# A change to a kernel

A Trainium2 kernel in raw Bass. Each change is traced through the code before it is run; then its result is given, and at the end why.

## The inputs

From the reference program:

~~~python
kernel_name = 'mk_conv_preact_d4_conv_nhwc128_r2_9071e2'
~~~

The reference program's inputs, by name, type and shape:

~~~text
x: float32 [16, 48, 48, 64]
L0_conv_Wf: float32 [64, 132]
L0_conv_bf: float32 [132]
L0_conv_k0: float32 [3, 3, 1, 64]
L0_conv_k1: float32 [5, 5, 1, 64]
L0_conv_k2: float32 [7, 7, 1, 64]
L0_conv_Wh: float32 [64, 64]
L0_conv_bh: float32 [64]
L0_conv_gamma: float32 [64]
L0_conv_beta: float32 [64]
L0_conv_Wp: float32 [64, 64]
L0_conv_bp: float32 [64]
L1_conv_ln_w: float32 [64]
L1_conv_ln_b: float32 [64]
L1_conv_w1: float32 [512, 64]
L1_conv_w2: float32 [64, 256]
L2_conv_A_kernel: float32 [64, 7, 7]
L2_conv_B_kernel: float32 [64, 7, 7]
L2_conv_gate_A_kernel: float32 [64, 7, 7]
L2_conv_gate_B_kernel: float32 [64, 7, 7]
L2_conv_W_out: float32 [64, 64]
L2_conv_b_out: float32 [64]
L3_conv_kernel: float32 [3, 3, 64, 64]
L3_conv_bias: float32 [64]
L3_conv_offset_w: float32 [3, 3, 64, 18]
L3_conv_offset_b: float32 [18]
~~~

## The kernel

This version passes the check below. Parts that the changes do not touch are left out, as marked.

~~~python
import concourse.bass as bass
from concourse import mybir
from collections import namedtuple
from contextlib import ExitStack
FP32 = mybir.dt.float32
BF16 = mybir.dt.bfloat16
I32 = mybir.dt.int32
U32 = mybir.dt.uint32
ALU = mybir.AluOpType
ACT = mybir.ActivationFunctionType
AX = mybir.AxisListType
B, H, W, C = 16, 48, 48, 64
# ... lines 13 to 15 left out
NR = H // 2
# ... lines 17 to 38 left out
NI = 4
# ... lines 40 to 70 left out
class Tensors:
    def __init__(self, nc, ctx, ins, out):
        def sb(name, shape, dt=FP32):
            return ctx.enter_context(nc.sbuf_tensor(name, shape, dt))
# ... lines 75 to 112 left out
def phase_prep(nc, T):
    I = T.ins
    with ExitStack() as ctx:
        def sb(name, shape, dt=FP32):
            return ctx.enter_context(nc.sbuf_tensor(name, shape, dt))
        S = sems(nc, ctx, "p_load p_taps p_const p_dve p_pe p_zero p_pad p_toep p_iota")
# ... lines 119 to 335 left out
class GroupNorm:
    USES = 4 * NI
    def __init__(self, nc, ctx, T):
        def sb(name, shape):
            return ctx.enter_context(nc.sbuf_tensor("gn_" + name, shape, FP32))
# ... lines 341 to 348 left out
        self.S = sems(nc, ctx, "gn_squared gn_reduced gn_summed gn_var gn_std")
    def use(self, G, stage, m):
        return G * self.USES + stage * NI + m
# ... lines 352 to 384 left out
    def rows(self, ap, np_, tiles):
        return bc(ap[0:np_, :], [np_, tiles, C], 1)
# ... lines 387 to 400 left out
        last = nc.tensor.matmul(ps, lhs_of(off), rhs_of(off), start=(k == 0), stop=(off == reach))
    return last
class Stages:
    COUNT = 6
    def __init__(self, nc, ctx):
        self.sem = sems(nc, ctx, "stage").stage
# ... lines 407 to 410 left out
class StageA:
    STEPS = [12, 4, 4] + [12, 8, 7] * (NI - 1) + [8, 6, 6] + [1, 1, 1]
# ... lines 413 to 416 left out
        self.S = sems(nc, ctx, "a_x_in0 a_x_in1 a_used a_xn a_xt_full a_xt_free a_q_full a_c_full a_q_free a_c_free a_q_out0 a_q_out1")
# ... lines 418 to 429 left out
    def sp(self, sp, G, k):
        nc, T, S = self.nc, self.T, self.S
        k, p = divmod(k, 3)
        if p:
            return
        x_in, q_out = (S.a_x_in0, S.a_x_in1), (S.a_q_out0, S.a_q_out1)
        def load(m):
            pair_dma(nc, sp, self.xs[:, m % 2, :, :], self.xd, G * NI + m, x_in[m % 2], True)
        def store(m):
            sp.wait_ge(S.a_q_free, 16 * G + 4 * m + 4)
            pair_dma(nc, sp, self.qs[:, m % 2, :, :], self.qd, G * NI + m, q_out[m % 2], False)
        if k == 0:
            self.st.enter(sp, G, 0)
            for u in range(2):
                sp.dma_start(self.xs[W:PITCH, u, :, :].rearrange("p r c -> p (r c)"), T.zgap[:, 0:NR * C]).then_inc(x_in[u], 16)
            load(0)
            load(1)
        if 1 <= k <= 2:
            sp.wait_ge(S.a_used, NI * G + k)
            load(k + 1)
        if k >= 2:
            store(k - 2)
        if k == 5:
# ... lines 453 to 459 stand in the diff
        m = k - 1
        if k == 0 and p == 0:
            self.st.enter(act, G, 0)
# ... lines 463 to 468 stand in the diff
                ps = self.pst[g % 2]
                nc.scalar.activation(self.xt[:, 4 * g:4 * g + 4, :], ps, ACT.Copy)
                for h in (0, PITCH):
# ... lines 472 to 479 stand in the diff
            for g in (0, 1) if p == 1 else (2, 3):
                act.wait_ge(S.a_q_full, 16 * G + 4 * m + g + 1)
# ... lines 482 to 487 stand in the diff
    def pe(self, pe, G, k):
        nc, T, S, gn = self.nc, self.T, self.S, self.gn
        k, p = divmod(k, 3)
        m = k - 1
        if k == 0 and p == 0:
            self.st.enter(pe, G, 0)
        if 1 <= k <= NI and p == 0:
            pe.wait_ge(S.a_xn, NI * G + m + 1)
            for g in range(6):
                upto(pe, S.a_xt_free, 24 * G + 6 * m + g - 1)
                for i in range(4):
                    last = nc.tensor.transpose(self.pst[g % 2][:, i, :], self.xn[:, m % 2, 4 * g + i, :], T.ident[0:PP, 0:PP])
                last.then_inc(S.a_xt_full, 1)
        if k < NI and p == 0:
            gn.pe_sum(pe, self.psn, PP, gn.use(G, 0, k))
        if 1 <= k <= NI and p:
            for g in (0, 1) if p == 1 else (2, 3):
                pe.wait_ge(S.a_xt_free, 24 * G + 6 * m + -(-(6 * g + 6) // 4))
                upto(pe, S.a_q_free, 16 * G + 4 * m + g)
                for i in range(6):
                    last = nc.tensor.matmul(self.psq[:, i, :], self.xt[:, 6 * g + i, :], T.wf[:, 0:C + 4], start=True, stop=True)
                last.then_inc(S.a_q_full, 1)
                if g < 3:
                    pe.wait_ge(S.a_xt_free, 24 * G + 6 * m + 2 * g + 2)
                    upto(pe, S.a_c_free, 12 * G + 3 * m + g)
                    for i in range(8):
                        last = nc.tensor.matmul(self.psc[:, i, :], self.xm[:, 8 * g + i, :], T.wf[:, C + 4:2 * C + 4], start=True, stop=True)
                    last.then_inc(S.a_c_full, 1)
        if k == NI and p == 2:
            pe.wait_ge(S.a_q_full, 16 * (G + 1))
            self.st.leave(pe)
    def dve(self, dve, link, G, k):
        nc, T, S, gn, v = self.nc, self.T, self.S, self.gn, self.nc.vector
        x_in = (S.a_x_in0, S.a_x_in1)
        k, p = divmod(k, 3)
        m = k - 1
        i = gn.use(G, 0, min(k, NI - 1))
        if k == 0 and p == 0:
            self.st.enter(dve, G, 0)
            v.memset(self.xn[:, :, :, C:C + 1], 1.0)
            v.memset(self.xm[:, :, W:PITCH], 0.0)
            v.memset(T.R[:, 0:C, :, 0:R0], 0.0)
            v.memset(T.R[:, 0:C, :, R0 + NR:R0 + NR + 2], 0.0)
        if k < NI and p == 0:
            dve.wait_ge(x_in[k % 2], 80 * G + 16 + 32 * (k // 2 + 1))
            gn.dve_sums(dve, PP, self.xs[:, k % 2, :, :], self.sq[:, :, :], i)
            gn.dve_var(dve, link, self.psn, PP, i)
        if 1 <= k <= NI and p:
            for g in (0, 1) if p == 1 else (2,):
                dve.wait_ge(S.a_c_full, 12 * G + 3 * m + g + 1)
                dst = T.R[:, 0:C, m, R0 + 8 * g:R0 + 8 * g + 8].rearrange("p c r -> p r c")
                v.tensor_copy(dst, self.psc).then_inc(S.a_c_free, 1)
        if k < NI and p == 2:
            gn.dve_scale(dve, link, PP, i)
            xu = self.xn[:, k % 2, :, 0:C]
            v.tensor_tensor(xu, self.xs[:, k % 2, :, :], gn.rows(gn.a, PP, NR), ALU.mult).then_inc(S.a_used, 1)
            dve.wait_ge(S.a_used, NI * G + k + 1)
            v.tensor_tensor(xu, xu, gn.rows(gn.d, PP, NR), ALU.add).then_inc(S.a_xn, 1)
        if k == NI and p == 2:
            dve.wait_ge(S.a_c_free, 12 * (G + 1))
            self.st.leave(dve)
class StageB:
    STEPS = [8] * 19
# ... lines 551 to 554 left out
        self.S = sems(nc, ctx, "b_t00 b_t01 b_t10 b_t11 b_t20 b_t21 b_gap b_halo b_c0 b_c1 b_c2 b_g0 b_g1 b_g2 b_mir b_acc b_mean b_ctx b_gt")
        S = self.S
# ... lines 557 to 567 left out
    def sp(self, sp, G, k):
        nc, T, S = self.nc, self.T, self.S
        def load(l, q):
            for hi in range(2):
                src = bass.AP(T.zl0.tensor, T.zl0.offset + ORG + PITCH * (1 - hi) - (W - 1) + BASE0[l] * PITCH + 4 * q * ZL0,
                              [[1, W], [ZL0, 4], [1, LB[l]]])
                dst = halves(self.tt[:, q % 2, OB[l]:OB[l] + 4 * LB[l]])[hi].rearrange("p (c t) -> p c t", c=4)
                sp.dma_start(dst, src).then_inc(self.t_in[l][q % 2], 16)
        if k == 0:
            self.st.enter(sp, G, 1)
            n = 2 * (OB[2] + 4 * LB[2])
            sp.dma_start(self.tt[W:PITCH, :, :].rearrange("p k t -> p (k t)"), T.zgap[:, 0:n]).then_inc(S.b_gap, 16)
            for q in range(2):
                for l in range(3):
                    load(l, q)
        for l in range(3):
            q = k + 1 - l
            if 2 <= q < 16:
                sp.wait_ge(self.full[l], 16 * G + q - 1)
                load(l, q)
        if k == 18:
            self.st.leave(sp)
    def pe(self, pe, G, k):
        nc, T, S = self.nc, self.T, self.S
        mid = slice(R0, R0 + NR)
# ... lines 593 to 610 left out
                    if l == 0:
                        return T.R[:, 4 * q + c, :, R0 + off:R0 + off + NR]
                    src = self.b1[:, q % 4, :, :] if l == 1 else self.b2[:, q % 3, :, :]
                    return src[:, NI * c:NI * c + NI, R0 + off:R0 + off + NR]
                last = conv_mms(nc, self.ps[l][:, NI * c:NI * c + NI, :], lhs, rhs, RD0[l])
            last.then_inc(self.full[l], 1)
        q = k - 2
        if 0 <= q < 16:
            upto(pe, S.b_acc, 16 * G + q - 1)
            nc.tensor.matmul(self.psm[q % 2], T.mirror[:, :], self.b2[:, q % 3, :, mid], start=True, stop=True).then_inc(S.b_mir, 1)
        if k == 18:
            pe.wait_ge(S.b_mean, 16 * (G + 1))
            for b in range(NI):
                last = nc.tensor.matmul(self.psg[:, b:b + 1], self.csum[:, :, b], T.onesp[:, 0:1], start=True, stop=True)
# ... lines 625 to 631 stand in the diff
            self.st.enter(act, G, 1)
        for l in range(3):
            q = k - l
            if not 0 <= q < 16:
                continue
            act.wait_ge(self.full[l], 16 * G + q + 1)
            if l == 0:
                upto(act, S.b_acc, 16 * G + q - 3)
                dst = self.b1[:, q % 4, :, mid]
            elif l == 1:
                upto(act, S.b_mir, 16 * G + q - 2)
                dst = self.b2[:, q % 3, :, mid]
            else:
# ... lines 645 to 650 stand in the diff
            act.wait_ge(S.b_gt, G + 1)
            self.st.leave(act)
    def dve(self, dve, link, G, k):
        nc, T, S, v = self.nc, self.T, self.S, self.nc.vector
        mid = slice(R0, R0 + NR)
        if k == 0:
            self.st.enter(dve, G, 1)
            for t in (self.b1, self.b2):
                v.memset(t[:, :, :, 0:R0], 0.0)
                last = v.memset(t[:, :, :, R0 + NR:NR + 4], 0.0)
            last.then_inc(S.b_halo, 1)
        q = k - 3
        if 0 <= q < 16:
            rc = T.R[:, 4 * q:4 * q + 4, :, mid]
            four = [PP, 4, NI, NR]
            def quad(t):
                return t.rearrange("p (c b) r -> p c b r", c=4)
            gate = [bc(T.R[:, C + 1 + l, :, mid], four, 1) for l in range(3)]
            x1, x3, pm = quad(self.b1[:, q % 4, :, mid]), quad(self.b3[:, q % 2, :, :]), quad(self.psm[q % 2])
            dve.wait_ge(S.b_g2, 16 * G + q + 1)
            v.tensor_reduce(self.csum[:, 4 * q:4 * q + 4, :].rearrange("p c b -> p (c b)"), self.b3[:, q % 2, :, :], AX.X, ALU.add).then_inc(S.b_mean, 1)
            link(v.tensor_tensor(rc, x1, gate[0], ALU.mult))
            dve.wait_ge(S.b_mir, 16 * G + q + 1)
            link(v.tensor_tensor(self.tmp[:, :, :, :], pm, gate[1], ALU.mult))
            link(v.tensor_tensor(rc, rc, self.tmp[:, :, :, :], ALU.add))
            link(v.tensor_tensor(self.tmp[:, :, :, :], x3, gate[2], ALU.mult))
            v.tensor_tensor(rc, rc, self.tmp[:, :, :, :], ALU.add).then_inc(S.b_acc, 1)
            dve.wait_ge(S.b_acc, 16 * G + q + 1)
        if k == 18:
            link(v.memset(T.R[:, C + 1, :, mid], 1.0))
            self.st.leave(dve)
class StageC:
    STEPS = [2, 8, 8, 4] + [8, 9, 12, 4] * (NI - 1) + [8, 1, 7, 1] + [1] * 4
# ... lines 684 to 687 left out
        self.S = sems(nc, ctx, "c_x_in0 c_x_in1 c_q_in0 c_q_in1 c_t_full c_t_free c_gw c_gwr c_m_full c_m_free c_xo c_sq c_var c_std c_aug c_x1 c_out0 c_out1")
# ... lines 689 to 708 left out
    def sp(self, sp, G, k):
        nc, T, S = self.nc, self.T, self.S
        k, p = divmod(k, 4)
        if p:
            return
        x_in, q_in, out = (S.c_x_in0, S.c_x_in1), (S.c_q_in0, S.c_q_in1), (S.c_out0, S.c_out1)
        def load_q(m):
            pair_dma(nc, sp, self.qs[:, m % 2, :, :], self.qd, G * NI + m, q_in[m % 2], True)
        def load_x(m):
            pair_dma(nc, sp, self.xs[:, m % 2, :, :], self.xd, G * NI + m, x_in[m % 2], True)
        if k == 0:
            self.st.enter(sp, G, 2)
            for u in range(2):
                for t, sem in ((self.qs, q_in), (self.xs, x_in)):
                    sp.dma_start(t[W:PITCH, u, :, :].rearrange("p r c -> p (r c)"), T.zgap[:, 0:NR * C]).then_inc(sem[u], 16)
            for u in range(2):
                load_q(u)
                load_x(u)
        if 1 <= k <= 2:
            sp.wait_ge(S.c_xo, NI * G + k)
            load_q(k + 1)
        if k >= 2:
            m = k - 2
            sp.wait_ge(S.c_x1, NI * G + m + 1)
            pair_dma(nc, sp, self.xs[:, m % 2, :, :], self.od, G * NI + m, out[m % 2], False)
            if m < 2:
                sp.wait_ge(out[m % 2], 64 * G + 32)
                load_x(m + 2)
        if k == 5:
            for u in range(2):
                sp.wait_ge(out[u], 64 * (G + 1))
            self.st.leave(sp)
    def pe(self, pe, G, k):
        nc, T, S = self.nc, self.T, self.S
# ... lines 743 to 764 left out
            for g in range(3):
                pe.wait_ge(S.c_t_free, 48 * G + t2 + 2 * g + 2)
                upto(pe, S.c_m_free, 24 * G + m2 + g - 1)
                for i in range(8):
                    last = nc.tensor.matmul(self.psm[(m2 + g) % 2][:, i, :], self.xt[:, 8 * g + i, :], T.wp[:, :], start=True, stop=True)
                last.then_inc(S.c_m_full, 1)
        if k < NI and p == 2:
            pe.wait_ge(S.c_gwr, NI * G + k + 1)
            for g in range(3):
                pe.wait_ge(S.c_t_free, 48 * G + t1 + 2 * g + 2)
                upto(pe, S.c_m_free, 24 * G + m1 + g - 1)
                for i in range(8):
                    last = nc.tensor.matmul(self.psm[(m1 + g) % 2][:, i, :], self.ct[:, 8 * g + i, :], T.wh[:, k % 2, :], start=True, stop=True)
                last.then_inc(S.c_m_full, 1)
# ... lines 779 to 798 stand in the diff
        if k < NI and p == 2:
            act.wait_ge(S.c_xo, NI * G + k + 1)
            nc.scalar.activation(self.sq[:, :, :], self.xo[:, u, :, 0:C], ACT.Square).then_inc(S.c_sq, 1)
        if k < NI and p == 3:
            act.wait_ge(S.c_var, NI * G + k + 1)
            nc.scalar.activation(self.rs[:, u, :], self.s2[:, u, :], ACT.Sqrt).then_inc(S.c_std, 1)
        if k == NI and p == 2:
            act.wait_ge(S.c_t_free, 48 * (G + 1))
            self.st.leave(act)
    def dve(self, dve, link, G, k):
        nc, T, S, v = self.nc, self.T, self.S, self.nc.vector
        x_in, q_in = (S.c_x_in0, S.c_x_in1), (S.c_q_in0, S.c_q_in1)
        k, p = divmod(k, 4)
        if k == 0 and p == 0:
# ... lines 813 to 847 left out
class StageL:
    HEAD = 3
    PER = 7
    STEPS = [17, 10, 14] + [14, 10, 10, 10, 10, 8, 12] * (NI - 1) + [14, 8, 6, 10, 10, 6, 8] + [1]
# ... lines 852 to 857 left out
        self.S = sems(nc, ctx, "l_in0 l_in1 l_xn l_sqh l_var l_std l_rstd l_ln l_hq l_tr_free l_tr_full l_ab_full l_relu l_fs l_gs l_g "
                               "l_gq l_o_full l_o_free l_x2 l_out0 l_out1")
# ... lines 860 to 878 left out
    def sp(self, sp, G, k):
        nc, T, S = self.nc, self.T, self.S
        lin, out = (S.l_in0, S.l_in1), (S.l_out0, S.l_out1)
        def load(m):
            with nc.allow_non_contiguous_dma(reason="256-byte rows"):
                sp.dma_start(self.xs[:, m % 2, :, :], self.sd[bass.ds(G * NI + m, 1), :, :, :].rearrange("a p j c -> (a p) j c")).then_inc(lin[m % 2], 16)
        if k == 0:
            self.st.enter(sp, G, 3)
            load(0)
            load(1)
        m, p = divmod(k - self.HEAD, self.PER)
        if k >= self.HEAD + self.PER and p == 0:
            m -= 1
            sp.wait_ge(S.l_x2, NI * G + m + 1)
            with nc.allow_non_contiguous_dma(reason="256-byte rows"):
                sp.dma_start(self.od[bass.ds(G * NI + m, 1), :, :, :].rearrange("a p j c -> (a p) j c"), self.xs[:, m % 2, :, :]).then_inc(out[m % 2], 16)
            if m + 2 < NI:
                sp.wait_ge(out[m % 2], 32 * G + 16)
                load(m + 2)
        if k == len(self.STEPS) - 1:
            for u in range(2):
                sp.wait_ge(out[u], 32 * (G + 1))
            self.st.leave(sp)
    def pe(self, pe, G, k):
        nc, T, S, gn = self.nc, self.T, self.S, self.gn
# ... lines 904 to 934 left out
        ahead = m < NI - 1
# ... lines 936 to 943 left out
        if p == 1 and ahead:
            gn.pe_sum(pe, self.psn, 128, gn.use(G, 1, m + 1))
        if p == 4:
            pe.wait_ge(S.l_gq, 2 * NI * G + 2 * m + 1)
            for q in range(3):
                g_transposes(m, q)
            products(m, 0)
        if p == 5:
            pe.wait_ge(S.l_gq, 2 * NI * G + 2 * m + 2)
            for q in range(3, 6):
                g_transposes(m, q)
        if p == 6:
            if ahead:
                h_transposes(m + 1)
            products(m, 1)
            products(m, 2)
# ... lines 960 to 966 stand in the diff
        def square(m):
            act.wait_ge(lin[m % 2], 32 * G + 16 * (m // 2 + 1))
            gn.act_square(act, self.xs[:, m % 2, :, :], self.sq[:, :, :], gn.use(G, 1, m))
        def square_h(m):
            act.wait_ge(S.l_xn, NI * G + m + 1)
            nc.scalar.activation(self.ex[:, :, :], self.xn[:, :, :], ACT.Square).then_inc(S.l_sqh, 1)
        def std_h(m):
            act.wait_ge(S.l_var, NI * G + m + 1)
            nc.scalar.activation(self.rs[:, :], self.s2[:, :], ACT.Sqrt).then_inc(S.l_std, 1)
        def layer_norm(m):
            act.wait_ge(S.l_rstd, NI * G + m + 1)
            for j in range(J):
                last = nc.scalar.activation(self.xn[:, j, :], self.xn[:, j, :], ACT.Identity, scale=self.rs[:, j:j + 1], bias=self.bs[:, j:j + 1])
            last.then_inc(S.l_ln, 1)
        def h_out(m):
            for q in range(J // 6):
                i = m * NT + q
                act.wait_ge(S.l_tr_full, NI * NT * G + i + 1)
                nc.scalar.activation(self.ht[:, 6 * q:6 * q + 6, :], self.ptr[i % 2], ACT.Copy).then_inc(S.l_tr_free, 1)
        def g_out(m, q):
            i = m * NT + J // 6 + q
            act.wait_ge(S.l_tr_full, NI * NT * G + i + 1)
            dst = self.gt[:, 3 * q:3 * q + 3, :, :].rearrange("p j a t -> p (j a) t")
            nc.scalar.activation(dst, self.ptr[i % 2], ACT.Copy).then_inc(S.l_tr_free, 1)
        def g_scaled(m, half):
            if half == 0:
                act.wait_ge(S.l_fs, NI * G + m + 1)
            for j in range(J // 2 * half, J // 2 * (half + 1)):
                last = nc.scalar.activation(self.g[:, j, :], self.g[:, j, :], ACT.Copy, scale=self.fs[:, j:j + 1])
            last.then_inc(S.l_gs, 1)
# ... lines 997 to 1028 stand in the diff
            layer_norm(m + 1)
# ... lines 1030 to 1040 stand in the diff
    def dve(self, dve, link, G, k):
        nc, T, S, gn, v = self.nc, self.T, self.S, self.gn, self.nc.vector
        lin = (S.l_in0, S.l_in1)
        shape = [128, J, C]
        xn = self.xn[:, :, :]
        def quantise(val, e, out, done):
            link(v.tensor_scalar(e.bitcast(I32), val.bitcast(I32), 0x7F800000, None, ALU.bitwise_and))
            link(v.tensor_scalar(e, e, 2.0 ** -6, 1.5 * 2.0 ** 20, ALU.max, ALU.mult))
            link(v.tensor_tensor(val, val, e, ALU.add))
            last = v.tensor_tensor(out, val, e, ALU.subtract)
            last.then_inc(done, 1) if done is not None else link(last)
        def sums(m):
            dve.wait_ge(lin[m % 2], 32 * G + 16 * (m // 2 + 1))
            gn.dve_sums(dve, 128, self.xs[:, m % 2, :, :], self.sq[:, :, :], gn.use(G, 1, m))
        def variance(m):
# ... lines 1056 to 1102 left out
        def result(m):
# ... lines 1104 to 1123 left out
        ahead = m < NI - 1
        if p == 0:
            g_of(m)
        if p == 1:
            if ahead:
                sums(m + 1)
            g_scale(m)
            if ahead:
                variance(m + 1)
        if p == 2 and ahead:
            normalise(m + 1)
        if p == 3:
            g_quantised(m, 0)
            if ahead:
# ... lines 1138 to 1140 left out
        if p == 5 and ahead:
            h_scaled(m + 1)
        if p == 6:
            if ahead:
                h_quantised(m + 1)
            result(m)
        if p == 6 and not ahead:
            self.st.leave(dve)
class StageD:
    STEPS = [14, 0, 0, 0] + [38, 0, 0, 0] + [9, 9, 9, 10] * NI + [12, 0, 0, 0]
# ... lines 1151 to 1154 left out
        self.S = sems(nc, ctx, "n_in0 n_in1 n_done n_out d_wd0 d_wd1 d_x0 d_x1 d_conv d_c d_e d_bt d_ga d_gc d_abs d_exp d_sp d_h d_at d_e2 d_zz")
        S = self.S
# ... lines 1157 to 1172 left out
        nc, T, S = self.nc, self.T, self.S
# ... lines 1174 to 1227 left out
    def pe(self, pe, G, k):
        nc, T, S, gn = self.nc, self.T, self.S, self.gn
# ... lines 1230 to 1257 left out
                rhs = self.px[:, m % 2, 0:BR:BR - 1, 0:BC_:BC_ - 1, ch]
                last = nc.tensor.matmul(self.pga[:, ch, :].rearrange("p (a b) -> p a b", a=2), self.wd[:, ch, 2, :], rhs, start=True, stop=True)
            if n == 1:
                last.then_inc(S.d_ga, 1)
                pe.wait_ge(S.d_ga, (NI + 1) * G + 1)
                pe.sem_inc(S.d_conv, 1)
        if n >= 2 and p == (0 if m == NI else 3):
            if m == NI:
                pe.wait_ge(S.d_gc, (NI + 1) * G + n - 1)
            for s in range(4):
                last = nc.tensor.transpose(self.pgt[:, s // 2, s % 2, :], self.gas[:, :, s], T.ident[0:WIN, 0:WIN])
            last.then_inc(S.d_ga, 1)
            pe.wait_ge(S.d_ga, (NI + 1) * G + n)
            if m < NI:
# ... lines 1272 to 1278 stand in the diff
        def square():
            act.wait_ge(self.x_in[k % 2], 64 * (NI // 2 * G + k // 2 + 1))
            if m >= 1:
                act.wait_ge(S.d_h, NI * G + m)
            gn.act_square(act, self.xs[k % 2][:, 3:NR + 3, :], self.sq, gn.use(G, 2, k))
        def gate(c):
            turn = 8 * (NI * G + m) + c
            act.wait_ge(S.d_c, turn + 1)
            upto(act, S.d_bt, turn - 1)
            nc.scalar.activation(self.eg[:, c % 2, :, :], self.psx[c % 2][:, :, 0:NPOS], ACT.Sigmoid).then_inc(S.d_e, 1)
        if k == 1 and p == 0:
# ... lines 1290 to 1298 stand in the diff
            if p == 2 and k < NI:
                gn.act_std(act, NH, gn.use(G, 2, k))
        if n >= 1 and p == (0 if m == NI else 3):
            act.wait_ge(S.d_ga, (NI + 1) * G + n)
            if n >= 2:
                for pr in range(2):
                    dst = apv(T.zz, (n - 2) * 96 + pr * 48 + 41, [list(T.zz.ap[0]), [PC, 2], [-2 * PC, PR], [-1, PC]])
                    got = self.pgt[:, pr, :, :]
                    src = apv(got, 0, [list(got.ap[0]), [WIN, 2], [HC, PR], [1, PC]])
                    last = nc.scalar.activation(dst, src, ACT.Sigmoid)
            if m < NI:
                last = nc.scalar.activation(self.gas[:, :, :], self.pga, ACT.Copy)
            last.then_inc(S.d_gc, 1)
        if 0 <= m < NI and p == 3:
# ... lines 1313 to 1328 left out
        nc, T, S, gn, v = self.nc, self.T, self.S, self.gn, self.nc.vector
# ... lines 1330 to 1383 left out
        T, S, v = self.T, self.S, self.nc.vector
# ... lines 1385 to 1389 left out
class StageF:
    STEPS = [10, 14, 6] + [16, 22, 6] + [22, 26, 6] * (NI - 2) + [16, 20, 6] + [12, 10, 8] + [1]
# ... lines 1392 to 1395 left out
        self.S = sems(nc, ctx, "f_in0 f_in1 f_pad f_one f_ta_full f_ta_free f_zz f_m_full f_m_free f_y_full f_y_free f_x3 f_xn f_dup f_off f_o_free "
                               "f_idx f_cw f_x3_out f_edge f_table f_i_out")
        S = self.S
# ... lines 1399 to 1416 left out
        self.py = bank(pb[3], 128, (J // 2, 54))
# ... lines 1418 to 1432 left out
    def sp(self, sp, G, k):
        nc, T, S = self.nc, self.T, self.S
# ... lines 1435 to 1481 left out
        if k == len(self.STEPS) - 1:
# ... lines 1483 to 1487 left out
    def pe(self, pe, G, k):
        nc, T, S, gn = self.nc, self.T, self.S, self.gn
# ... lines 1490 to 1536 left out
        new, mid, old = a < NI, 0 <= b < NI, 0 <= c < NI
        if p == 0:
            for g in range(8):
                if new:
# ... lines 1541 to 1545 left out
            if mid:
                x_turn(0)
                x_turn(1)
        if p == 1:
            if new:
                out_turn(0)
            if mid:
# ... lines 1553 to 1555 left out
            if new:
                out_turn(1)
            if mid:
                x_turn(3)
            if old:
                taps(1, 4, 9)
            if new:
                out_turn(2)
            if mid:
                x_turn(4)
                x_turn(5)
        if p == 2:
            if old:
                combine()
            if new:
                gn.pe_sum(pe, self.psn, NH, gn.use(G, 3, a))
# ... lines 1572 to 1578 stand in the diff
        def taps(half):
            act.wait_ge(S.f_y_full, 2 * (NI * G + c) + half + 1)
            upto(act, S.f_off, NI * G + c)
            dst = self.ys[:, :, J // 2 * half:J // 2 * half + J // 2, :].rearrange("p d t k -> p t d k")
            nc.scalar.activation(dst, self.py.rearrange("p t (d k) -> p t d k", d=3), ACT.Copy).then_inc(S.f_y_free, 1)
        def moves(g):
            if g == 0:
                if b < 2:
                    act.wait_ge(S.f_pad, 32 * (G + 1))
                else:
                    act.wait_ge(S.f_y_full, 2 * (NI * G + b - 1))
            act.wait_ge(S.f_ta_full, 56 * G + self.turn_x(b) + g + 1)
            def move(p0, shift, j0, j1, q0, qs):
                t = (self.xlr if shift else self.xc)[b % 2][p0:p0 + C, :]
                n = (NH - q0 + qs - 1) // qs
# ... lines 1594 to 1602 left out
                last = move(C, -1, 0, 4, 0, 1)
            else:
                move(C, -1, 1, 4, 0, 1)
                last = move(C, -1, 0, 1, 1, 2)
            last.then_inc(S.f_ta_free, 1)
        if k == 0:
            self.st.enter(act, G, 5)
        new, mid, old = a < NI, 0 <= b < NI, 0 <= c < NI
        if p == 0:
            if new:
                if a:
                    act.wait_ge(S.f_m_full, 3 * (NI * G + a))
                for g in range(8):
                    act.wait_ge(S.f_ta_full, 56 * G + self.turn_h(a) + g + 1)
                    base = (PR - 1 - g // 2) * W + PC - 1 - 3 * (g % 2)
# ... lines 1618 to 1640 stand in the diff
            nc.scalar.activation(self.xn[:, :, 1, :], self.xn[:, :, 0, :], ACT.Copy).then_inc(S.f_dup, 1)
        if k == len(self.STEPS) - 1:
            act.wait_ge(S.f_y_free, 2 * NI * (G + 1))
            self.st.leave(act)
    def dve(self, dve, link, G, k):
        nc, T, S, gn, v = self.nc, self.T, self.S, self.gn, self.nc.vector
        j, p = divmod(k, 3)
        xs = self.xs[:, j % 2, :, :]
        if k == 0:
            self.st.enter(dve, G, 5)
            v.memset(self.ht[C:C + 2, :], 1.0).then_inc(S.f_one, 1)
        if p == 0 and j < NI:
            dve.wait_ge(S.f_ta_free, 56 * G + self.turn_h(j) + 8)
            hd, zz = self.ht[0:C, :], T.zz[:, 96 * j:96 * j + 96].rearrange("c (a r b w) -> c a r b w", a=2, r=PR, b=2)
# ... lines 1655 to 1679 left out
        if k == len(self.STEPS) - 1:
            self.st.leave(dve)
    def places(self, dve, link, G, m):
        nc, T, S, v = self.nc, self.T, self.S, self.nc.vector
# ... lines 1684 to 1704 left out
class Deform:
    TILES = B * J
    PARTS = ((0, 4), (4, KK))
    NB = 2
    def __init__(self, nc, ctx, T, pv, pw, pc):
        def sb(name, shape, dt=FP32):
            return ctx.enter_context(nc.sbuf_tensor("e_" + name, shape, dt))
        self.nc, self.T = nc, T
        self.S = sems(nc, ctx, "e_i_in0 e_i_in1 e_xr_in0 e_xr_in1 e_cw e_g0a e_g0b e_g1a e_g1b e_vw e_add e_v_full e_v_free e_o_full e_res e_out e_one")
        S = self.S
# ... lines 1715 to 1729 left out
    def sp_begin(self, sp):
        sp.sem_inc(self.S.e_res, 1)
    def load(self, sp, i, F, tables, places):
        nc, T, S, f = self.nc, self.T, self.S, F.S
# ... lines 1734 to 1741 left out
        if i == 0:
            sp.wait_ge(S.e_res, 1)
# ... lines 1744 to 1747 left out
    def store(self, sp, i):
        nc, S = self.nc, self.S
        sp.wait_ge(S.e_res, 3 * (i + 1) + 1)
# ... lines 1751 to 1753 left out
        nc, T, S = self.nc, self.T, self.S
# ... lines 1755 to 1764 left out
    def pe_begin(self, pe):
        pe.sem_inc(self.S.e_v_full, 1)
        pe.wait_ge(self.S.e_one, 1)
    def products(self, pe, t):
        nc, T, S = self.nc, self.T, self.S
        pe.wait_ge(S.e_v_free, t + 1)
        if t % 6 == 0:
            pe.wait_ge(S.e_res, t // 6 + 1)
        o = self.pso[:, t % 6, :]
        for q in range(4):
            nc.tensor.matmul(o, self.vt[:, q, :], T.wk[:, q, :], start=(q == 0), stop=False)
        last = nc.tensor.matmul(o, self.vt5[:, :], T.wk5[:, :], start=False, stop=True)
        if t % 6 == 5:
            last.then_inc(S.e_o_full, 1)
    def turns(self, pe, t):
        nc, T, S = self.nc, self.T, self.S
        vw = self.vw[t % 2]
# ... lines 1782 to 1789 stand in the diff
                                        start=(a == 0), stop=(a == 1), is_transpose=True)
        last.then_inc(S.e_v_full, 1)
    def act_begin(self, act):
        pass
    def copy(self, act, t):
        nc, S = self.nc, self.S
        act.wait_ge(S.e_v_full, t + 2)
        nc.scalar.activation(self.vt[:, :, :], self.psv, ACT.Copy)
        nc.scalar.activation(self.vt5[0:C, :], self.psw, ACT.Copy).then_inc(S.e_v_free, 1)
    def dve_begin(self, dve):
        self.nc.vector.memset(self.vt5[C:C + 1, :], 1.0).then_inc(self.S.e_one, 1)
        dve.sem_inc(self.S.e_vw, 4)
    def weigh(self, dve, t):
        nc, S, v = self.nc, self.S, self.nc.vector
# ... lines 1804 to 1813 left out
        dve.wait_ge(S.e_v_full, t)
        for part, (k0, k1) in enumerate(self.PARTS):
            dve.wait_ge(self.gin[k][part], (t // self.NB + 1) * (k1 - k0) * 16)
            w = self.cwp[:, j % (J // 2), k0:k1, :]
            dst = self.vw[t % 2][:, :, k0:k1, :].rearrange("p a k c -> p k a c")
            v.tensor_tensor(dst, self.gb[k][:, 4 * k0:4 * k1, :].rearrange("p (k a) c -> p k a c", a=4),
                            bc(w, [128, k1 - k0, 4, C], 3), ALU.mult).then_inc(S.e_vw, 1)
        dve.wait_ge(S.e_vw, 2 * (t + 1) + 4)
        vw = self.vw[t % 2]
        v.tensor_tensor(vw[:, 0:2, :, :], vw[:, 0:2, :, :], vw[:, 2:4, :, :], ALU.add).then_inc(S.e_add, 1)
    def result(self, dve, r):
        S, v = self.S, self.nc.vector
        m, q = divmod(r, 3)
        u = m % 2
# ... lines 1828 to 1833 stand in the diff
    order = [(s, k, w) for s, stage in enumerate(stages) for k, w in enumerate(stage.STEPS) if w]
    early = next(i for i, (s, k, _) in enumerate(order) if isinstance(stages[s], StageD) and k == 0)
    at = next(i for i, (s, k, _) in enumerate(order) if isinstance(stages[s], StageL) and k == StageL.HEAD + 2 * StageL.PER + 2)
    return order[:at + 1] + [order[early]] + order[at + 1:early] + order[early + 1:]
def plan(stages, fstage):
    steps = sequence(stages)
    total = sum(w for _, _, w in steps)
    order, clock, due, tiles, ready, loaded, tables, stored, copies = [], 0.0, 0.0, 0, 0, 0, 0, 0, 0
    last = Deform.TILES - 1
# ... lines 1843 to 1862 stand in the diff
            store()
    def load():
        nonlocal loaded
        order.append(("load", loaded, tables, ready))
        loaded += 1
    def store():
        nonlocal stored
        order.append(("store", stored))
# ... lines 1871 to 1877 stand in the diff
                if fstage.placed(k) is not None:
                    if tiles == J * loaded:
                        due = clock
                    ready += 1
            space = total / Deform.TILES * NGRP if tables < B - NI + 1 else 9.0
            if loaded < ready and (loaded < 2 or tiles >= J * (loaded - 1) + 6):
                load()
# ... lines 1885 to 1891 stand in the diff
    with ExitStack() as ctx:
        pb = [ctx.enter_context(nc.psum_tensor(f"e_p{n}", [128, 512], FP32)) for n in ("v", "w", "c")]
        E = Deform(nc, ctx, T, *pb)
        gn = GroupNorm(nc, ctx, T)
        st = Stages(nc, ctx)
        T.R = ctx.enter_context(nc.sbuf_tensor("region", [PP, C + 4, NI, RW], FP32))
        flat = T.R[:, :, :, :].rearrange("p c b r -> p (c b r)")
        T.H = flat[0:NPAT, 0:NI * C * NPOS].rearrange("p (m c k) -> p m c k", m=NI, c=C)
        T.spare = flat[0:NH, NI * C * NPOS:NI * C * NPOS + NR * C].rearrange("p (j c) -> p j c", j=NR)
        T.gate = flat[0:NPAT, NI * C * NPOS + NR * C:NI * C * NPOS + NR * C + 16 * NPOS].rearrange("p (u c k) -> p u c k", u=2, c=8)
        T.zz = ctx.enter_context(nc.sbuf_tensor("d_zz", [C, NI * 96], FP32))[:, :]
        stages = []
        for name in "abcldf":
            with ExitStack() as tmp:
                p = [tmp.enter_context(nc.psum_tensor(f"{name}_p{k}", [128, 512], FP32)) for k in range(5)]
                args = {"a": (gn, p), "b": (p,), "c": (p,), "l": (gn, p), "d": (gn, p), "f": (gn, p)}[name]
                kind = {"a": StageA, "b": StageB, "c": StageC, "l": StageL, "d": StageD, "f": StageF}[name]
                stages.append(kind(nc, ctx, tmp, T, st, *args))
        order = plan(stages, stages[5])
        dve_links = nc.alloc_semaphore(name="links")
        block = ctx.enter_context(nc.Block())
        @block.sync
        def _(sp):
# ... lines 1915 to 1921 stand in the diff
                    E.store(sp, n)
            sp.wait_ge(E.S.e_out, 16 * B)
        @block.gpsimd
        def _(pool):
            for t in range(Deform.TILES):
                E.pool(pool, t)
        @block.tensor
        def _(pe):
# ... lines 1930 to 1936 stand in the diff
                    E.turns(pe, n)
        @block.scalar
# ... lines 1939 to 1945 stand in the diff
        def _(dve):
            link = Link(dve, dve_links)
# ... lines 1948 to 1954 stand in the diff
                    E.result(dve, n)
def build(nc, ins, out):
    with ExitStack() as ctx:
        T = Tensors(nc, ctx, ins, out)
        phase_prep(nc, T)
        body(nc, T)
_INS = ['x', 'L0_conv_Wf', 'L0_conv_bf', 'L0_conv_k0', 'L0_conv_k1', 'L0_conv_k2', 'L0_conv_Wh', 'L0_conv_bh',
        'L0_conv_gamma', 'L0_conv_beta', 'L0_conv_Wp', 'L0_conv_bp', 'L1_conv_ln_w', 'L1_conv_ln_b', 'L1_conv_w1',
        'L1_conv_w2', 'L2_conv_A_kernel', 'L2_conv_B_kernel', 'L2_conv_gate_A_kernel', 'L2_conv_gate_B_kernel',
        'L2_conv_W_out', 'L2_conv_b_out', 'L3_conv_kernel', 'L3_conv_bias', 'L3_conv_offset_w', 'L3_conv_offset_b']
def kernel(**inputs):
    import numpy as _np
    import concourse.bacc as _bacc
    from concourse import mybir as _mybir
# ... lines 1969 to 1979 left out
~~~

## The check

Each version is built for the chip and then run in the instruction-level simulator with its race detector on. The run must end, and the outputs must be finite and agree with the reference within bounds. A version can fail by a data race, a semaphore race, a deadlock, NaN or inf, wrong values, a read of memory that it has not written, or a refusal by the build. The simulator fills memory that was never written with NaN and refuses most reads of bytes that still belong to an earlier tile.

## Change 1, to the kernel above

~~~diff
--- before.py
+++ after.py
@@ -453,7 +453,7 @@
             for u in range(2):
                 sp.wait_ge(q_out[u], 64 * (G + 1))
             self.st.leave(sp)
-    def act(self, act, G, k):
+    def act(self, act, G, k, between):
         nc, T, S, gn = self.nc, self.T, self.S, self.gn
         x_in, q_out = (S.a_x_in0, S.a_x_in1), (S.a_q_out0, S.a_q_out1)
         k, p = divmod(k, 3)
@@ -463,6 +463,8 @@
         if k < NI and p == 0:
             act.wait_ge(x_in[k % 2], 80 * G + 16 + 32 * (k // 2 + 1))
             gn.act_square(act, self.xs[:, k % 2, :, :], self.sq[:, :, :], gn.use(G, 0, k))
+            if k == 0:
+                between()
         if 1 <= k <= NI and p == 0:
             for g in range(6):
                 act.wait_ge(S.a_xt_full, 24 * G + 6 * m + g + 1)
@@ -472,8 +474,12 @@
                     dst = apv(self.xm[:, :, :], 4 * g * PP + h + W - 1, [list(self.xm[:, :, :].ap[0]), [PP, 4], [-1, W]])
                     last = nc.scalar.activation(dst, ps[:, :, h:h + W], ACT.Copy)
                 last.then_inc(S.a_xt_free, 1)
+                if g == 0:
+                    between()
         if k < NI and p == 1:
             gn.act_std(act, PP, gn.use(G, 0, k))
+        if k > NI or (k == 0 and p):
+            between()
         if 1 <= k <= NI and p:
             if m >= 2 and p == 1:
                 act.wait_ge(q_out[m % 2], 64 * G + 32)
@@ -482,6 +488,8 @@
                 dst = T.R[:, C:C + 4, m, R0 + 6 * g:R0 + 6 * g + 6].rearrange("p c r -> p r c")
                 nc.scalar.activation(dst, self.psq[:, :, C:C + 4], ACT.Copy)
                 nc.scalar.activation(self.qs[:, m % 2, 6 * g:6 * g + 6, :], self.psq[:, :, 0:C], ACT.Copy).then_inc(S.a_q_free, 1)
+                if g % 2 == 0:
+                    between()
         if k == NI and p == 2:
             act.wait_ge(S.a_q_free, 16 * (G + 1))
             self.st.leave(act)
@@ -625,7 +633,7 @@
             last.then_inc(S.b_ctx, 1)
             pe.wait_ge(S.b_ctx, G + 1)
             self.st.leave(pe)
-    def act(self, act, G, k):
+    def act(self, act, G, k, between):
         nc, T, S = self.nc, self.T, self.S
         mid = slice(R0, R0 + NR)
         if k == 0:
@@ -645,6 +653,7 @@
                 upto(act, S.b_acc, 16 * G + q - 1)
                 dst = self.b3[:, q % 2, :, :]
             nc.scalar.activation(dst, self.ps[l], ACT.Gelu).then_inc(self.done[l], 1)
+        between()
         if k == 18:
             act.wait_ge(S.b_ctx, G + 1)
             nc.scalar.activation(T.gw[:, :, C], self.psg, ACT.Gelu, scale=2.0).then_inc(S.b_gt, 1)
@@ -779,20 +788,25 @@
         if k == NI and p == 2:
             pe.wait_ge(S.c_m_full, 24 * (G + 1))
             self.st.leave(pe)
-    def act(self, act, G, k):
+    def act(self, act, G, k, between):
         nc, T, S = self.nc, self.T, self.S
         k, p = divmod(k, 4)
         if k == 0 and p == 0:
             self.st.enter(act, G, 2)
+        if not (1 <= k <= NI and p == 0 or k < NI and p == 1):
+            between()
         if 1 <= k <= NI and p == 0:
             t2 = self.turns(k, True, 6)
             for g in range(6):
                 act.wait_ge(S.c_t_full, 48 * G + t2 + g + 1)
                 nc.scalar.activation(self.xt[:, 4 * g:4 * g + 4, :], self.pst[g % 2][0:C + 1, :, :], ACT.Copy).then_inc(S.c_t_free, 1)
+                if g == 0:
+                    between()
         u, t1 = k % 2, self.turns(k, False, 6)
         if k < NI and p == 1:
             act.wait_ge(S.c_gw, NI * G + k + 1)
             nc.scalar.activation(T.wh[C:C + 1, u, :], self.psw[C:C + 1, 0:C], ACT.Copy).then_inc(S.c_gwr, 1)
+            between()
             for g in range(6):
                 act.wait_ge(S.c_t_full, 48 * G + t1 + g + 1)
                 nc.scalar.activation(self.ct[:, 4 * g:4 * g + 4, :], self.pst[g % 2], ACT.Copy).then_inc(S.c_t_free, 1)
@@ -960,7 +974,7 @@
         if p == 6 and not ahead:
             pe.wait_ge(S.l_o_full, 3 * NI * (G + 1))
             self.st.leave(pe)
-    def act(self, act, G, k):
+    def act(self, act, G, k, between):
         nc, T, S, gn = self.nc, self.T, self.S, self.gn
         NT = J // 6 + J // 3
         lin = (S.l_in0, S.l_in1)
@@ -997,32 +1011,43 @@
         if k == 0:
             self.st.enter(act, G, 3)
             square(0)
+            between()
             gn.act_std(act, 128, gn.use(G, 1, 0))
         if k == 1:
+            between()
             square_h(0)
             std_h(0)
         if k == 2:
             layer_norm(0)
             h_out(0)
+            between()
         m, p = divmod(k - self.HEAD, self.PER)
+        if m == NI:
+            between()
         if k < self.HEAD or m == NI:
             return
         ahead = m < NI - 1
+        if p == 3 or p == 6 and not ahead:
+            between()
         if p == 0:
             for j in range(J):
                 act.wait_ge(S.l_ab_full, NI * J * G + J * m + j + 1)
                 upto(act, S.l_g, NI * J * G + J * m + max(j - 2, 0))
                 nc.scalar.activation(self.ra[:, j % 3, :], self.pab[j % 3][:, 0, :], ACT.Relu).then_inc(S.l_relu, 1)
+                if j == 0:
+                    between()
             if ahead:
                 square(m + 1)
         if p == 1:
             if ahead:
                 gn.act_std(act, 128, gn.use(G, 1, m + 1))
+            between()
         if p == 2:
             g_scaled(m, 0)
             if ahead:
                 square_h(m + 1)
             g_scaled(m, 1)
+            between()
             if ahead:
                 std_h(m + 1)
         if p == 3 and ahead:
@@ -1030,11 +1055,16 @@
         if p == 4:
             for q in range(3):
                 g_out(m, q)
+                if q == 0:
+                    between()
         if p == 5:
             for q in range(3, 6):
                 g_out(m, q)
+                if q == 3:
+                    between()
         if p == 6 and ahead:
             h_out(m + 1)
+            between()
         if p == 6 and not ahead:
             act.wait_ge(S.l_tr_free, NI * NT * (G + 1))
             self.st.leave(act)
@@ -1272,7 +1302,7 @@
                 pe.sem_inc(S.d_conv, 1)
         if k == NI + 2 and p == 0:
             self.st.leave(pe)
-    def act(self, act, G, k):
+    def act(self, act, G, k, between):
         nc, T, S, gn = self.nc, self.T, self.S, self.gn
         k, p = divmod(k, 4)
         m, n = k - 2, k - 1
@@ -1290,9 +1320,13 @@
             self.st.enter(act, G, 4)
         if k < 2 and p == 0:
             square()
+        if not 0 <= m < NI:
+            between()
+        if k < 2 and p == 0:
             gn.act_std(act, NH, gn.use(G, 2, k))
         if 0 <= m < NI:
             gate(2 * p)
+            between()
             gate(2 * p + 1)
             if p == 0 and k < NI:
                 square()
@@ -1572,7 +1606,7 @@
         if k == len(self.STEPS) - 1:
             pe.wait_ge(S.f_off, NI * (G + 1))
             self.st.leave(pe)
-    def act(self, act, G, k):
+    def act(self, act, G, k, between):
         nc, T, S, gn = self.nc, self.T, self.S, self.gn
         j, p = divmod(k, 3)
         a, b, c = j, j - 1, j - 2
@@ -1618,23 +1652,34 @@
                     hd = self.ht[0:C, :]
                     dst = apv(hd, base, [list(hd.ap[0]), [-1, 3], [PR * W, BR], [PC, BC_]])
                     nc.scalar.activation(dst, self.pth[g % 2], ACT.Copy, bias=1e-6 * 255.0 / 256.0, scale=255.0 / 256.0).then_inc(S.f_ta_free, 1)
+                    if g == 0:
+                        between()
             if old:
                 taps(0)
+                if not new:
+                    between()
             if mid:
                 moves(0)
                 moves(1)
         if p == 1:
+            if not mid and new:
+                between()
             if mid:
                 moves(2)
+                between()
                 moves(3)
             if old:
                 taps(1)
+                if not mid:
+                    between()
             if new:
                 act.wait_ge(S.f_x3, NI * G + a + 1)
                 gn.act_square(act, self.xs[:, a % 2, :, :], self.sq[:, :, :], gn.use(G, 3, a))
             if mid:
                 moves(4)
                 moves(5)
+        if p == 2 or k == len(self.STEPS) - 1:
+            between()
         if p == 2 and new:
             gn.act_std(act, NH, gn.use(G, 3, a))
             act.wait_ge(S.f_xn, NI * G + a + 1)
@@ -1782,8 +1827,6 @@
         pe.wait_ge(S.e_add, t + 1)
         for q in range(5):
             nq = min(2, KK - 2 * q)
-            if q == 4 and t % 6 == 0:
-                pe.wait_ge(S.e_res, t // 6 + 1)
             dst = self.psv[:, q, :] if q < 4 else self.psw
             for a in range(2):
                 last = nc.tensor.matmul(dst, vw[:, a, 2 * q:2 * q + nq, :].rearrange("p k c -> p (k c)"), T.ident[:, :],
@@ -1828,6 +1871,7 @@
         if q == 0:
             dve.wait_ge(self.xr_in[u], 16 * (m // 2 + 1))
         dve.wait_ge(S.e_o_full, r + 1)
+        dve.wait_ge(S.e_v_full, min(6 * r + 8, self.TILES + 1))
         xr = self.xr[:, u, 6 * q:6 * q + 6, :]
         v.tensor_tensor(xr, xr, self.pso, ALU.add).then_inc(S.e_res, 1)
 def sequence(stages):
@@ -1843,20 +1887,22 @@
     def copy():
         nonlocal copies
         if copies < min(tiles - 1, last + 1):
-            order.append(("copy", copies))
             copies += 1
+            return copies - 1
     def tile(t):
         nonlocal tiles
+        c = copy()
+        if c is not None:
+            order.append(("copy", c))
+        if t >= 3 and (t - 3) % 6 == 5:
+            order.append(("result", (t - 3) // 6))
         if t <= last:
             order.append(("weigh", t))
-        if t >= 2:
+        if 2 <= t <= last + 2:
             order.append(("products", t - 2))
-            if (t - 2) % 6 == 5:
-                order.append(("result", (t - 2) // 6))
         if 1 <= t <= last + 1:
             order.append(("turns", t - 1))
         tiles = t + 1
-        copy()
         if loaded < ready and (loaded < 2 or tiles >= J * (loaded - 1) + 6):
             load()
         if tiles >= J * (stored + 1) + 5:
@@ -1871,7 +1917,7 @@
         stored += 1
     for g in range(NGRP):
         for s, k, w in steps:
-            order.append(("stage", s, g, k))
+            order.append(("stage", s, g, k, copy()))
             clock += w
             if stages[s] is fstage:
                 tables += fstage.table_of(k) is not None
@@ -1885,7 +1931,7 @@
             while tiles < J * loaded and due <= clock:
                 tile(tiles)
                 due += space
-    while tiles <= last + 2:
+    while tiles <= last + 3:
         tile(tiles)
     return order + [("store", B - 1)]
 def body(nc, T):
@@ -1915,7 +1961,7 @@
             E.sp_begin(sp)
             for kind, n, *more in order:
                 if kind == "stage":
-                    stages[n].sp(sp, *more)
+                    stages[n].sp(sp, *more[:2])
                 elif kind == "load":
                     E.load(sp, n, stages[5], *more)
                 elif kind == "store":
@@ -1930,7 +1976,7 @@
             E.pe_begin(pe)
             for kind, n, *more in order:
                 if kind == "stage":
-                    stages[n].pe(pe, *more)
+                    stages[n].pe(pe, *more[:2])
                 elif kind == "products":
                     E.products(pe, n)
                 elif kind == "turns":
@@ -1939,7 +1985,8 @@
         def _(act):
             for kind, n, *more in order:
                 if kind == "stage":
-                    stages[n].act(act, *more)
+                    g, k, tile = more
+                    stages[n].act(act, g, k, lambda: tile is not None and E.copy(act, tile))
                 elif kind == "copy":
                     E.copy(act, n)
         @block.vector
@@ -1948,7 +1995,7 @@
             E.dve_begin(dve)
             for kind, n, *more in order:
                 if kind == "stage":
-                    stages[n].dve(dve, link, *more)
+                    stages[n].dve(dve, link, *more[:2])
                 elif kind == "weigh":
                     E.weigh(dve, n)
                 elif kind == "result":
~~~

### Trace

**1. Hunks in order.**
- StageA `act`: new argument `between`, called at four kinds of place.
- StageB `act`: `between()` once after the `l` loop.
- StageC `act`: called at the top, at `g == 0`, or after the `c_gwr` increment.
- StageL, StageD and StageF `act`: calls spread over the steps. StageD's `square()`/`act_std` branch is split in two.
- `Deform.turns`: the `e_res` wait before the write of `psw` (q == 4) goes.
- `Deform.result`: an added wait on `e_v_full`.
- `plan`: `copy()` returns a number, `result` moves one tile later and ahead of `weigh`, the stage tuple gains a field, and the final loop runs to `last + 3`.
- `body`: `more[:2]` for SP, PE and DVE; ACT passes a lambda.

**2. Is `between()` called exactly once in every step?** A missed call loses a copy and stalls `products`; a double call adds an increment of `e_v_free`.

StageA has 18 steps, k 0..5. For k=0 p=0 the call is under `if k == 0`. For k=0 p=1,2 it is `(k == 0 and p)`. For k=1..4 p=0 it is `g == 0`. At p=1, g runs over (0,1) and only 0 is even; at p=2, over (2,3) and only 2 is even. For k=5, `k > NI`. Once each.

StageB calls outside the `for l`, so `continue` cannot skip it.

StageC: the top condition excludes exactly "1..4 with p=0" and "k<4 with p=1", and those two branches each call once.

**3. StageL, 32 steps.** k=0,1,2 call once each, and `divmod(-3, 7)` gives m=-1, so `m == NI` stays false. k=31 gives m=4: one call, then return. In the body, p=0 calls at j=0, p=1 and p=2 once each, p=3 at the top, p=4 at q=0, p=5 at q=3. p=6 with `ahead` calls after `h_out`, and without it at the top. Once each.

**4. StageD and StageF.** D's listed steps are k=0, 1 and 6 with p=0 (zero weights are dropped by `if w`), plus k=2..5 with all p. The first three meet `not 0 <= m < NI` (m=-2, -1, 4); the others call between the two gates.

F has 19 steps. At p=0, j=0..3 are `new` and call at g=0; j=4,5 are `old` and not `new`. j=6 is k=18 and meets the last-step clause. At p=1, j=0 has `not mid and new`, j=1..4 call after `moves(2)`, j=5 is `old` and not `mid`. p=2 calls once. The counts hold throughout.

**5. Tuple unpacking.** `("stage", s, g, k, copy())` leaves `more` with three entries. `more[:2]` is (g, k), as the SP, PE and DVE methods expect, and ACT unpacks all three. The lambda is called inside the same iteration, so late binding of `tile` does no harm. `load` entries keep (tables, ready).

**6. Does every copy come in time for its products?** Before `tile(t)`, `tiles` is t, so `copies < min(t-1, last+1)` allows copies up to t-2. A stage may already have emitted it; otherwise the tile's first line does. Thus copy t-2 precedes `products(t-2)` in the list. Copy 0 is emitted by tile 2 at the latest, and tile last+2 emits copy `last`. Each copy c waits for `e_v_full >= c + 2`. `pe_begin` gives 1 and turns 0..c give c+1 more, and `turns(c)` is listed in tile c+1, before any place that can emit copy c. A copy in the middle of a stage therefore waits only on earlier PE work.

**7. Can the new result wait close a cycle?** Result 0 is emitted at t=8, since (8-3)%6=5. It needs `e_o_full >= 1` (products 5, tile 7) and `e_v_full >= 8` (turns 6, tile 7). Turns 6 needs `e_add >= 7`, from weigh 6 in tile 6, earlier on the vector queue. PE then reaches `products(6)` in tile 8, which needs `e_res >= 2`: 1 from `sp_begin` and 1 from result 0. Result 0 needs nothing from tile 8 onward. In the middle, r=3 waits for 26, which is turns 24, listed in tile 25; the result is in tile 26.

At the end, t=last+3 gives r=last//6 when the tile count is a multiple of 6. Then 6r+8 is TILES+2, and `min` cuts it to TILES+1, exactly what turns `last` produces. The extra tile emits no `products`, owing to `t <= last + 2`. No cycle, and the last result is not lost.

**8. What did the removed wait protect?** It stood just before the write of `psw` and waited for the DVE read of `pso`. That suggests that `psw` and `pso` share a bank (128 and 384 fp32 columns would fill one); the layout lines 1715-1729 are left out. Now `turns(6)` writes `psw` without it. Could DVE be reading `pso` then? No: result 0 waits for `e_v_full >= 8`, which comes from the last transpose of turns 6 itself. The next PE write is `products(6)`, held by `pe.wait_ge(S.e_res, t // 6 + 1)`. So PE writes and the DVE read remain ordered on both sides.

Would the transposes' clearing of written-bits spoil `pso`? Products 0..5 are complete groups by then, and clearing touches bits, not data. `products(6)` starts afresh with `start=(q == 0)`.

**9. ACT against DVE in that bank.** Copy 6 waits for `e_v_full >= 8`, the same value as result 0. It reads `psv`, then `psw`, and its wait does not keep DVE from reading `pso` then. Before the change, turns 6 came after result 0, so copy 6 did too, and copy 5 came before products 5. Now neither of these two waits orders the two reads. The Trainium skill's PSUM page says that reads by ScalarE and VectorE of one bank and quadrant collide on the chip, even at disjoint columns. If the bank is shared, this is a real hardware hazard. The bytes are disjoint and both sides only read, so no value depends on the order; whether the check counts read against read cannot be told from the lines.

**10. Other buffers.** `vt` is rewritten by copy c after turns c, which follows products c-1 on PE, and MATMULs complete in program order. `psv` is rewritten by turns c after products c-1 has waited for `e_v_free >= c`. For the store, result 3i+2 lands at tile J*(i+1)+2, taking three results to an image (J=18); the store is listed two tiles later (the last image's at the end of the list) and waits on `e_res` besides. `e_v_full` is incremented only by PE, so the new wait has one source.

**11. Weighing.** Call counts, order and end cases hold, and no deadlock or wrong value was found. The riskiest new access is the PE write of `psw` without its wait, closed by `dve.wait_ge(S.e_v_full, min(6 * r + 8, self.TILES + 1))`. What remains open is the ScalarE and VectorE read pair of step 9, which would show as a bank conflict. A pass is forecast, with that as the main doubt.

Verdict before the run: it passes the check (chance of passing: 62 in 100).

### Result

The version failed with a data race.

~~~text
PsumBankConflict: PSUM bank conflict (core 0): DVE READ(e_pw) and the earlier Activation READ(e_pw) both use PSUM bank 1, partitions 0-31, and nothing orders them: the earlier instruction is Activation instruction #796 and engine DVE is only synchronized with Activation instructions through #792.
Prior Instruction I-32698 : ACT Activation out=[dt.float32@e_vt5_set:[[128, 64], [1, 128]]] in=[dt.float32@e_pw_set:[[512, 64], [1, 128]], 0, 1, 0] func=ActivationFunctionType.Copy  update:S[e_v_free]++1
Current Instruction I-39200 : DVE TensorTensor wait:S[e_v_full]>=14 out=[dt.float32@e_xr_set+384:[[2304, 128], [1, 384]]] in=[dt.float32@e_xr_set+384:[[2304, 128], [1, 384]], dt.float32@e_pw_set+128:[[512, 128], [1, 384]]] op=AluOpType.add  update:S[e_res]++1
~~~

## Trying a fix

Step 9 found this read pair. The Vector instruction's wait for 14 is `6 * r + 8` with r = 1; Activation #796, reading `e_pw`, is copy 12, released by the same count. Result r must instead wait for copy 6r+6, count 6r+7 of `e_v_free`, capped at TILES.

~~~diff
--- before.py
+++ after.py
@@ -1872,5 +1872,5 @@
             dve.wait_ge(self.xr_in[u], 16 * (m // 2 + 1))
         dve.wait_ge(S.e_o_full, r + 1)
-        dve.wait_ge(S.e_v_full, min(6 * r + 8, self.TILES + 1))
+        dve.wait_ge(S.e_v_free, min(6 * r + 7, self.TILES))
         xr = self.xr[:, u, 6 * q:6 * q + 6, :]
         v.tensor_tensor(xr, xr, self.pso, ALU.add).then_inc(S.e_res, 1)
~~~

Copy 6r+6 itself waits for turns 6r+6, so the new wait orders both the `psw` write and its read before the read of `pso`. Copy 6r+7 stays behind `products(6r+6)`, which waits for the result. The copy is listed before the result, at the end too: r = 47 needs 288 of 288 copies. No cycle appears; a hidden conflict in left-out lines is the remaining risk. Chance of passing: 88 in 100.

The patched version passed the check.

The run confirms that the new wait removes the reported conflict and ends without deadlock; the patched version was not run on a chip. It is a cure: copy 6r+6 now finishes before result r reads `pso`. It gives up the overlap of that copy with the result; the removed PE wait stays removed, and `turns` may still run ahead of the result. The sole patched hunk was tested alone.

## Why change 1 failed

The deciding rule is in the Trainium skill's PSUM page: two engines that access one bank and quadrant at the same time collide, reads against reads and disjoint columns included. That page reports wrong data and status 1004 on the chip. This kernel there: not run.

Before the change, `pe.wait_ge(S.e_res, t // 6 + 1)` before the `psw` write held those turns until the result was done, and the copy behind them.

The trace in hindsight. Step 9 found the mechanism, then let it go, since "whether the check counts read against read cannot be told from the lines". Step 11 called it only "the main doubt" and forecast a pass. The PSUM page that step 9 itself cited includes ScalarE reads against VectorE reads. Step 9's sentence that "no value depends on the order" is false on the chip, where colliding readers mostly get wrong data. A hazard with no ordering edge should have decided the forecast.

The other condition left open, "If the bank is shared", could be judged from the code. The removed `e_res` wait stood exactly at `q == 4`, before the `psw` write; a DVE read of `pso` could need that only if the two share a bank. Step 8 drew this inference, and step 9 made it a condition again. The message bears it out: both instructions read `e_pw`, the Activation its first 128 columns and the Vector instruction the 384 after them.

Step 11 took the result's new wait as closing the riskiest access. It closes PE against DVE only. The message names result 1, not result 0; why result 0 was not reported first cannot be read from it.

To carry over. When a wait before a PSUM write is removed and its reader is instead made to wait on the producer, list every other engine's access to that bank that the removed wait had held back, directly or through the writer. If such an access and the reader's touch one bank and quadrant, even as reads of disjoint columns, they need an order between them.
